# A change to a kernel

A Trainium2 kernel in raw Bass. Each change is traced through the code before it is run; then its result is given, and at the end why.

## The inputs

From the reference program:

~~~python
kernel_name = 'mk_gnn_preln_d4_gnn_r8_a684e5'
~~~

The reference program's inputs, by name, type and shape:

~~~text
x: float32 [12500, 32]
src: int32 [400000]
dst: int32 [400000]
edge_attr_16: float32 [400000, 16]
edge_weight: float32 [400000]
L0_gnn_W1f: float32 [80, 64]
L0_gnn_b1f: float32 [64]
L0_gnn_W2f: float32 [64, 32]
L0_gnn_b2f: float32 [32]
L0_gnn_W1b: float32 [80, 64]
L0_gnn_b1b: float32 [64]
L0_gnn_W2b: float32 [64, 32]
L0_gnn_b2b: float32 [32]
L0_gnn_W1n: float32 [64, 64]
L0_gnn_b1n: float32 [64]
L0_gnn_W2n: float32 [64, 32]
L0_gnn_b2n: float32 [32]
L2_gnn_eps: float32 [1]
L3_gnn_W1: float32 [32, 64]
L3_gnn_b1: float32 [64]
L3_gnn_W2: float32 [64, 32]
L3_gnn_b2: float32 [32]
~~~

## The kernel

This version passes the check below. Parts that the changes do not touch are left out, as marked.

~~~python
from contextlib import ExitStack
import numpy as np
import concourse.bass as bass
from concourse import mybir
F32 = mybir.dt.float32
BF16 = mybir.dt.bfloat16
I32 = mybir.dt.int32
ALU = mybir.AluOpType
ACT = mybir.ActivationFunctionType
AX = mybir.AxisListType.X
P = 128
TILES = 25
GROUP = P * TILES
CHUNK = 5
CHUNKS = TILES // CHUNK
COLS = CHUNK * P
BANK = 512
D = 32
DE = 16
H = 64
WINDOW = P - DE
LANES = 125
# ... lines 23 to 30 stand in the diff
    PER = n_nodes // LANES
    NG = n_edges // GROUP
    PAIRS = (NG - 1) // 2
    assert PER * LANES == n_nodes and NG * GROUP == n_edges and NG % 2 == 1 and NG <= P
    ROWS = -(-(n_nodes + SPAN) // P) * P
    FILL = ROWS // P
    NC = NG * CHUNKS
    SPANS = max(NC // SPAN_CHUNKS, 1)
    BLOCKS = -(-n_nodes // P)
    assert BLOCKS % 2 == 0 and BLOCKS * CHUNK <= BANK
    even = (NC - (SPANS - 1) * SPAN_CHUNKS) * COLS * P / n_nodes
    DEEP = int(-(-(even + 6.5 * even ** 0.5) // P))
    CAPACITY = DEEP * P
    STRIDE = CAPACITY * SPANS
    RECORDS = BLOCKS * STRIDE
# ... lines 46 to 48 left out
    def dram(name, shape, dt=F32):
        return nc.dram_tensor(name, shape, dt).ap()
# ... lines 51 to 59 left out
    pre_dst = dram("pre_dst", [n_nodes + P, P])
    bin_cols = dram("bin_cols", [NG, P, TILES])
    start_cols = dram("start_cols", [NG, P, TILES])
# ... lines 63 to 71 stand in the diff
    sums = [dram(f"sums{n}", [ROWS, w]) for n, w in enumerate(widths)]
    fwd_sum = dram("fwd_sum", [ROWS, D])
    fwd_general = dram("fwd_general", [ROWS, D])
    bwd_sum = dram("bwd_sum", [ROWS, D])
    ctx = ExitStack()
    with ctx:
        def sb(name, shape, dt=F32, c=ctx):
            return c.enter_context(nc.sbuf_tensor(name, shape, dt))
        def sem(name, c=ctx):
            return c.enter_context(nc.semaphore(name))
        def cleared(sems):
            with nc.Block() as block:
                @block.sync
                def _(sp):
                    for s in sems:
                        sp.sem_clear(s)
# ... lines 88 to 90 left out
        column = sb("column", [P, P])
        row_id = sb("row_id", [P, 1])
        before = sb("before", [P, P])
# ... lines 94 to 99 stand in the diff
        ones_f = sb("ones_f", [1, P])
        span_no = sb("span_no", [P, NC])
        keep = sb("keep", [1, NC])
        span_row = sb("span_row", [1, SPANS], I32)
        worst = sb("worst", [P, CHUNK])
# ... lines 105 to 109 left out
        class Chain:
            def __init__(self, eng, s):
                self.eng, self.s, self.n = eng, s, 0
            def __call__(self, ins):
# ... lines 114 to 120 stand in the diff
            ints = sb("ints", [P, SPAN], I32, c=c)
            column_f = sb("column_f", [P, SPAN], c=c)
            span_i = sb("span_i", [P, NC], I32, c=c)
            z_ready, filled, made, v = (sem(n) for n in ("z_ready", "filled", "made", "const_v"))
            IOTAS = 3 + (SPANS > 1)
            with nc.Block() as block:
                @block.vector
                def _(dve):
# ... lines 129 to 137 left out
                    dve.wait_ge(made, IOTAS)
                    step(nc.vector.tensor_copy(column_f[:, :], ints[:, :]))
# ... lines 140 to 145 stand in the diff
                    step(nc.vector.memset(gather_parts[:, :], 0.0))
                    for n in range(PARTS):
# ... lines 148 to 162 left out
                def _(sp):
# ... lines 164 to 167 left out
                    tails = [(pre_dst[n_nodes:n_nodes + P], P)] + [(t[n_nodes:BLOCKS * P], D) for t in feats] * (BLOCKS * P > n_nodes)
                    for t, w in tails:
# ... lines 170 to 176 stand in the diff
            src_i, dst_i = (big(n, dt=I32) for n in ("src_i", "dst_i"))
# ... lines 178 to 182 left out
            place = sb("place", [NG, P, TILES, 2], c=c)
# ... lines 184 to 402 left out
        def row_group(table, g, first=0, count=TILES):
# ... lines 404 to 412 left out
        def merge_steps(dve, s, count, cols, row, same, earlier, twin, away, to_row, rest=6):
            def add(ins, n):
                ins.then_inc(s, 1)
                dve.wait_ge(s, count + n)
# ... lines 417 to 496 left out
        def weighted_sum(tag, table, total, weights):
            with ExitStack() as c:
# ... lines 499 to 506 left out
                p_sum = [c.enter_context(nc.psum_tensor(f"{tag}_p{k}", [WINDOW, BANK], F32)) for k in range(2)]
                s_got = [sem(f"{tag}_got{k}") for k in range(2)]
                s_in, s_hot, s_summed, s_used, s_old = ([sem(f"{tag}_{n}{k}", c) for k in range(2)]
                                                       for n in ("in", "hot", "summed", "used", "old"))
# ... lines 511 to 526 stand in the diff
                    def _(sp):
                        def load(k, g, i):
                            sp.wait_ge(s_summed[k], i + 1)
                            sp.dma_start(src_i[k][:, :], at_group(a["src"], g)).then_inc(s_in[k], DMA)
                            sp.dma_start(local[k][:, :], at_group(local_cols, g)).then_inc(s_in[k], DMA)
                            sp.dma_start(wgt[k][:, :], at_group(weights, g)).then_inc(s_in[k], DMA)
                        def add_window(k, g, i):
                            base = fetch_base(sp, g)
                            rows = window_rows(sp, total, base)
                            sp.dma_start(old[k][:, :], rows).then_inc(s_old[k], DMA)
                            sp.wait_ge(s_used[k], i + 2)
# ... lines 538 to 572 stand in the diff
                        def gather(k, i):
                            pool.wait_ge(s_in[k], i * (LOADS * DMA) + LOADS * DMA)
                            pool.sem_inc(s_turn, 1)
# ... lines 576 to 586 left out
                    def _(dve):
                        def one_hot(k, i):
                            dve.wait_ge(s_in[k], i * (LOADS * DMA) + LOADS * DMA)
# ... lines 590 to 647 stand in the diff
                        def sum_group(k, i):
                            pe.wait_ge(s_got[k], i * (TILES * DMA) + TILES * DMA)
                            pe.wait_ge(s_hot[k], i * 2 + 2)
                            pe.wait_ge(s_used[k], i + 1)
                            for t in range(TILES):
                                last = nc.tensor.matmul(p_sum[k][:, 0:D], hot[k][:, t, :], got[k][:, t, :],
# ... lines 654 to 666 stand in the diff
                            pe.sem_inc(s_count, RING)
                            for k in range(2):
# ... lines 669 to 676 stand in the diff
                                        count_block(k, i * 2 + k)
                            if BOTH < PAIRS:
                                with pe.Fori(BOTH, PAIRS) as i:
                                    for k in range(2):
# ... lines 681 to 688 stand in the diff
                parts = sb(f"{tag}_parts", [P, BLOCKS, SPLIT], BF16, c=c)
                piece = [sb(f"{tag}_piece{q}", [P, PIECE, SPAN], BF16, c=c) for q in range(PIECES)]
                wide = sb(f"{tag}_wide", [SPLIT, SPAN], c=c)
# ... lines 692 to 695 left out
                p_node = c.enter_context(nc.psum_tensor(f"{tag}_p_node", [P, BANK], F32))
# ... lines 697 to 772 left out
        def edge_mlp(pe, n, w1, hot_t_chunk, gathered, p_hidden, p_flow, hidden, w2, b2, s_hidden, s_relu, s_flow):
# ... lines 774 to 783 left out
            for t in range(CHUNK):
                last = nc.tensor.matmul(p_flow[:, t * 2 * D:(t + 1) * 2 * D], hidden[:, t * P:(t + 1) * P], w2[:, :],
# ... lines 786 to 791 stand in the diff
            src_i = [sb(f"e_src_i{k}", [P, TILES], I32, c=c) for k in range(2)]
# ... lines 793 to 799 left out
            ranked = sb("e_ranked", [P, CHUNK, BLOCKS], c=c)
            rank = sb("e_rank", [P, CHUNK], c=c)
# ... lines 802 to 811 stand in the diff
            old = [sb(f"e_old{k}", [WINDOW, D], c=c) for k in range(2)]
            new = [sb(f"e_new{k}", [WINDOW, D], c=c) for k in range(2)]
            p_hidden = c.enter_context(nc.psum_tensor("e_p_hidden", [P, 2, BANK], F32))
            p_flow = c.enter_context(nc.psum_tensor("e_p_flow", [P, BANK], F32))
            p_rank = c.enter_context(nc.psum_tensor("e_p_rank", [P, BANK], F32))
            p_carry = c.enter_context(nc.psum_tensor("e_p_carry", [1, BANK], F32))
            p_sum = [c.enter_context(nc.psum_tensor(f"e_p_sum{k}", [WINDOW, BANK], F32)) for k in range(2)]
            s_in, s_got, s_used, s_old = ([sem(f"e_{n}{k}", ctx if n == "got" else c) for k in range(2)]
# ... lines 820 to 828 stand in the diff
            top, held = sb("e_top", [1, 1], c=c), sb("e_held", [1, 1], c=c)
            s_fits, s_turn_v, s_worst_in = (sem(f"e_{n}", c) for n in ("fits", "worst_step", "worst_in"))
            WEIGHTS = 4 + 2 * (2 + CHUNK)
            with nc.Block() as block:
# ... lines 833 to 880 left out
                def _(pool):
# ... lines 882 to 885 left out
                    def group(k, i, following):
# ... lines 887 to 889 left out
                        for m in range(CHUNKS):
                            if following is not None:
                                for t in range(m * CHUNK, (m + 1) * CHUNK):
# ... lines 893 to 910 stand in the diff
                            gather(0, t)
# ... lines 912 to 917 left out
                        for q in range(2):
                            pool.wait_ge(s_recs[q], ((NC + 1 - q) // 2) * (CHUNK * DMA))
                    when_fast(pool, fast)
                @block.vector
# ... lines 922 to 927 stand in the diff
                        q = j % 2
                        part = slice(m * CHUNK, (m + 1) * CHUNK)
                        count = [0]
                        def add(ins):
                            count[0] += 1
                            ins.then_inc(s_step, 1)
                            dve.wait_ge(s_step, n * STEPS + count[0])
                        dve.wait_ge(s_summed, n + 1)
                        nc.vector.tensor_tensor(own[q][:, :, :], column[:, 0:BLOCKS].unsqueeze(1).to_broadcast([P, CHUNK, BLOCKS]),
                                                bins[k][:, part].unsqueeze(2).to_broadcast([P, CHUNK, BLOCKS]), ALU.is_equal).then_inc(s_step, 1)
                        nc.vector.tensor_scalar(hot_t[k][0:WINDOW, part, :], local_row[k][0:WINDOW, part, :],
                                                row_id[0:WINDOW, 0:1], None, ALU.is_equal).then_inc(s_step, 1)
# ... lines 940 to 947 stand in the diff
                        add(nc.vector.tensor_tensor(ranked[:, :, :], p_rank[:, 0:CHUNK * BLOCKS].rearrange("p (t b) -> p t b", t=CHUNK),
                                                    own[q][:, :, :], ALU.mult))
# ... lines 950 to 953 left out
                        add(nc.vector.tensor_scalar(slot[:, :], slot[:, :], at, None, ALU.add))
                        add(nc.vector.tensor_scalar(away[:, :], slot[:, :], -1.0, spare_record[:, 0:1], ALU.mult, ALU.add))
# ... lines 956 to 962 stand in the diff
                        nc.vector.tensor_tensor(new[k][:, :], p_sum[k][:, 0:D], old[k][:, :], ALU.add).then_inc(s_used[k], 1)
                    def fast():
# ... lines 965 to 971 left out
                                add_old(k, i)
# ... lines 973 to 978 stand in the diff
                    step = Chain(dve, s_fits)
                    dve.wait_ge(s_worst_in, 2 * DMA)
# ... lines 981 to 986 left out
                def _(act):
                    act.wait_ge(s_w, WEIGHTS * DMA)
                    def chunk(k, m, i):
# ... lines 990 to 995 left out
                        for bank, (t0, t1) in enumerate(BANKS):
                            last = nc.scalar.activation(hidden[:, t0 * P:t1 * P], p_hidden[:, bank, 0:(t1 - t0) * P], ACT.Relu,
                                                        bias=b1[:, 0:1])
                        last.then_inc(s_relu, 1)
# ... lines 1000 to 1008 stand in the diff
                                    chunk(k, m, i)
                        for m in range(CHUNKS):
# ... lines 1011 to 1013 left out
                def _(pe):
                    pe.wait_ge(s_w, WEIGHTS * DMA)
                    pe.wait_ge(s_const, 2)
                    def chunk(k, m, i):
# ... lines 1018 to 1030 left out
                        for t in range(CHUNK):
                            last = nc.tensor.matmul(p_carry[:, 0:BLOCKS], ones[:, 0:1], own[q][:, t, :], start=False, stop=t == CHUNK - 1)
                        last.then_inc(s_ranked, 1)
                        first = m * CHUNK
# ... lines 1035 to 1041 stand in the diff
                        for t in range(CHUNK):
                            last = nc.tensor.matmul(p_sum[k][:, 0:D], hot[q][:, t, :], flow[:, t, :],
# ... lines 1044 to 1050 left out
                    def fast():
# ... lines 1052 to 1054 left out
                            group(0, i)
                            group(1, i)
# ... lines 1057 to 1069 stand in the diff
            g_ints = [sb(f"g_int{n}", [P, CHUNK], I32, c=c) for n in range(2)]
            g_cols = [sb(f"g_col{n}", [P, CHUNK], c=c) for n in range(2)]
            got = [sb(f"g_got{n}", [P, CHUNK, P], c=c) for n in range(2)]
# ... lines 1073 to 1077 left out
            flow = sb("g_flow", [P, CHUNK, 2 * D], c=c)
            merged = [sb(f"g_merged{n}", [P, CHUNK, D], c=c) for n in range(2)]
            b1, w2, b2 = sb("g_b1", [P, 1], c=c), sb("g_w2", [P, 2 * D], c=c), sb("g_b2", [1, CHUNK, 2 * D], c=c)
            p_hidden = c.enter_context(nc.psum_tensor("g_p_hidden", [P, 2, BANK], F32))
            p_flow = c.enter_context(nc.psum_tensor("g_p_flow", [P, BANK], F32))
# ... lines 1083 to 1089 stand in the diff
            g_loads = 7
            half = BLOCKS // 2
            WEIGHTS = 2 + 2 * (2 + CHUNK)
            with nc.Block() as block:
                @block.sync
                def _(sp):
# ... lines 1096 to 1111 stand in the diff
                        for n, w1 in enumerate((a["L0_gnn_W1f"], a["L0_gnn_W1b"])):
                            sp.dma_start(w_e[WINDOW:P, n * H:(n + 1) * H], w1[2 * D:2 * D + DE]).then_inc(g_w, DMA)
# ... lines 1114 to 1159 left out
                def _(dve):
                    def fast():
                        with dve.Fori(0, half) as i:
# ... lines 1163 to 1170 stand in the diff
                        nc.vector.memset(w2[:, :], 0.0).then_inc(g_zeroed, 1)
                        with dve.Fori(0, NG) as g:
                            for m in range(CHUNKS):
# ... lines 1174 to 1178 left out
                                for d in range(2):
                                    nc.vector.tensor_copy(merged[d][:, :, :], p_merged[:, d * CHUNK * D:(d + 1) * CHUNK * D].rearrange(
                                        "p (t f) -> p t f", t=CHUNK)).then_inc(g_copied, 1)
                    both_paths(dve, all_fit, fast, general)
# ... lines 1183 to 1193 stand in the diff
                            act.wait_ge(g_hidden, n + 1)
                            for bank, (t0, t1) in enumerate(BANKS):
# ... lines 1196 to 1203 left out
                def _(pe):
# ... lines 1205 to 1216 stand in the diff
                        with pe.Fori(0, NC) as n:
# ... lines 1218 to 1225 left out
                            for d in range(2):
                                for t in range(CHUNK):
                                    at = (d * CHUNK + t) * D
                                    last = nc.tensor.matmul(p_merged[:, at:at + D], same[d][:, t, :], flow[:, t, (1 - d) * D:(2 - d) * D],
# ... lines 1230 to 1236 stand in the diff
            b2 = sb("b2n", [LANES, D], c=c)
            p_in, v = sem("part_in"), sem("part_v")
# ... lines 1239 to 1275 left out
        def node_step(tag, constants, kept, ops, roots, total, width=D):
# ... lines 1277 to 1376 left out
~~~

## The check

Each version is built for the chip and then run in the instruction-level simulator with its race detector on. The run must end, and the outputs must be finite and agree with the reference within bounds. A version can fail by a data race, a semaphore race, a deadlock, NaN or inf, wrong values, a read of memory that it has not written, or a refusal by the build. The simulator fills memory that was never written with NaN and refuses most reads of bytes that still belong to an earlier tile.

## Change 1, to the kernel above

~~~diff
--- before.py
+++ after.py
@@ -23,8 +23,9 @@
 EPS = 1e-5
 SPAN = 512
 SPAN_CHUNKS = 5 * CHUNKS
-REC = D + 2
 PARTS = 3
+REC = PARTS * D + 2
+WORDS = REC // 2
 SPLIT = PARTS * D + 1
 DMA = 16
 def build(nc, a, out, n_nodes, n_edges):
@@ -63,9 +64,10 @@
     place_cols = dram("place_cols", [NG, P, TILES, 2])
     chunk_ends = [dram(f"chunk_{n}", [NG, CHUNKS]) for n in ("low", "high")]
     chunk_base = dram("chunk_base", [NG, CHUNKS])
-    records = dram("records", [RECORDS + P, REC])
+    records = dram("records", [RECORDS + P, WORDS])
     HALVES = [(0, SPANS // 2), (SPANS // 2, SPANS)] if SPANS > 1 else [(0, 1)]
     counts = [dram(f"counts{lo}", [hi - lo, P, BLOCKS, SPAN], BF16) for lo, hi in HALVES]
+    local_table = dram("local_table", [BLOCKS, P, DEEP * SPANS * 2])
     worst_rank = dram("worst_rank", [P, CHUNK])
     feats = [dram(f"feats{n}", [BLOCKS * P, D]) for n in range(4)]
     widths = [D, D + 1, D, D]
@@ -94,6 +96,7 @@
         spare = sb("spare", [P, 1])
         spare_record = sb("spare_record", [P, 1])
         column_b = sb("column_b", [P, SPAN], BF16)
+        column_s = sb("column_s", [P, P], BF16)
         gather_parts = sb("gather_parts", [SPLIT, D + 1])
         behind = sb("behind", [P, P], BF16)
         ones = sb("ones", [P, P], BF16)
@@ -114,7 +117,7 @@
                 self.n += 1
                 ins.then_inc(self.s, 1)
                 self.eng.wait_ge(self.s, self.n)
-        empty = sb("empty", [P, 1, STRIDE // P * REC])
+        empty = sb("empty", [P, 1, STRIDE // P * REC], BF16)
         emptied = sem("emptied")
         with ExitStack() as c:
             zero = sb("zero", [P, FILL * (D + 1)], c=c)
@@ -140,6 +143,7 @@
                     step(nc.vector.tensor_scalar(column_b[:, :], column_f[:, :], -SPAN / 2, None, ALU.add))
                     step(nc.vector.tensor_copy(span_no[:, :], span_i[:, :]))
                     step(nc.vector.tensor_copy(column[:, :], ints[:, 0:P]))
+                    step(nc.vector.tensor_copy(column_s[:, :], ints[:, 0:P]))
                     step(nc.vector.tensor_copy(row_id[:, :], spare.ap().bitcast(I32)))
                     step(nc.vector.tensor_scalar(before[:, :], column[:, :], row_id[:, 0:1], None, ALU.is_lt))
                     step(nc.vector.tensor_scalar(identity[:, :], column[:, :], row_id[:, 0:1], None, ALU.is_equal))
@@ -170,7 +174,7 @@
                         sp.dma_start(t, zero[0:t.shape[0], 0:w]).then_inc(filled, DMA)
                     sp.wait_ge(filled, DMA * (len(tables) + len(tails)))
                     sp.dma_start(records[0:RECORDS].rearrange("(p b r) c -> p b (r c)", p=P, b=BLOCKS),
-                                 empty[:, 0:1, :].to_broadcast([P, BLOCKS, STRIDE // P * REC])).then_inc(emptied, DMA)
+                                 empty.ap().bitcast(F32).to_broadcast([P, BLOCKS, STRIDE // P * WORDS])).then_inc(emptied, DMA)
         with ExitStack() as c:
             def big(name, shape=(NG, P, TILES), dt=F32):
                 return sb(name, list(shape), dt, c=c)
@@ -511,16 +515,18 @@
                 s_stored, s_turn = sem(f"{tag}_stored", c), sem(f"{tag}_turn", c)
                 BIN = DEEP * SPANS
                 RING = 5 if SPANS % 5 == 0 else 2
-                rec = [sb(f"{tag}_rec{k}", [P, DEEP, SPANS, REC], c=c) for k in range(1)] * 2
-                from_hot = [sb(f"{tag}_from_hot{k}", [P, DEEP, SPANS, P], BF16, c=c) for k in range(1)] * 2
+                place = [sb(f"{tag}_place{k}", [P, DEEP, SPANS, 2], c=c) for k in range(2)]
+                place_b = [sb(f"{tag}_place_b{k}", [P, DEEP, SPANS, 2], BF16, c=c) for k in range(2)]
+                from_hot = [sb(f"{tag}_from_hot{k}", [P, DEEP, SPANS, P], BF16, c=c) for k in range(2)]
                 to_hot = [sb(f"{tag}_to_hot{r}", [P, DEEP, SPAN], BF16, c=c) for r in range(RING)]
                 counted = [sb(f"{tag}_counted{k}", [P, SPANS, SPAN], BF16, c=c) for k in range(2)]
                 p_count = [c.enter_context(nc.psum_tensor(f"{tag}_p_count{r}", [P, BANK], F32)) for r in range(RING)]
-                s_rec, s_from, s_to, s_count, s_copied, s_kept, s_kept_free = (
-                    sem(f"{tag}_{n}", c) for n in ("rec", "from", "to", "count", "copied", "kept", "kept_free"))
+                s_place, s_kept = ([sem(f"{tag}_{n}{k}", c) for k in range(2)] for n in ("place", "kept"))
+                s_from, s_to, s_count, s_copied = (sem(f"{tag}_{n}", c) for n in ("from", "to", "count", "copied"))
                 g_sync, g_gpsimd, g_vector, g_tensor, g_scalar, g_stage = general_sum(c, tag, table, total, D, weights)
                 half = BLOCKS // 2
                 assert half <= PAIRS or n_nodes < 12500
+                KEPT = len(HALVES) * DMA
                 BOTH = min(half, PAIRS)
                 with nc.Block() as block:
                     @block.sync
@@ -538,35 +544,29 @@
                             sp.dma_start(rows, new[k][:, :]).then_inc(s_stored, DMA)
                             sp.wait_ge(s_stored, (g + 1) * DMA)
                             sp.sem_inc(s_turn, 1)
-                        def load_block(b):
-                            sp.wait_ge(s_count, b * SPANS + RING)
-                            sp.dma_start(rec[0][:, :, :, :].rearrange("p d s c -> p d (s c)"),
-                                         records[bass.ds(b * STRIDE, STRIDE)].rearrange("(d p s) c -> p d (s c)", d=DEEP, p=P)).then_inc(s_rec, DMA)
-                        def keep_block(k, b):
-                            sp.wait_ge(s_copied, b * SPANS + (SPANS + RING))
-                            for table, (lo, hi) in zip(counts, HALVES):
-                                sp.dma_start(table[:, :, bass.ds(b, 1), :].rearrange("s p o n -> p (s o) n"), counted[k][:, lo:hi, :]).then_inc(s_kept, DMA)
-                            sp.wait_ge(s_kept, b * (len(HALVES) * DMA) + len(HALVES) * DMA)
-                            sp.sem_inc(s_kept_free, 1)
+                        def load_block(k, b, turn):
+                            sp.wait_ge(s_to, (turn + 1) * SPANS)
+                            table = local_table[b] if isinstance(b, int) else local_table[bass.ds(b % BLOCKS, 1)].rearrange("o p n -> (o p) n")
+                            sp.dma_start(place[k][:, :, :, :].rearrange("p d s w -> p (d s w)"), table).then_inc(s_place[k], DMA)
                         def fast():
                             load(0, 0, 0)
+                            load_block(0, 0, 0)
                             with sp.Fori(0, BOTH) as i:
                                 for k in range(2):
-                                    load_block(i * 2 + k)
                                     load(1 - k, i * 2 + (k + 1), i + k)
+                                    load_block(1 - k, i * 2 + (k + 1), i * 2 + (k + 1))
                                     add_window(k, i * 2 + k, i)
-                                    keep_block(k, i * 2 + k)
                             if BOTH < half:
                                 with sp.Fori(BOTH, half) as i:
                                     for k in range(2):
-                                        load_block(i * 2 + k)
-                                        keep_block(k, i * 2 + k)
+                                        load_block(1 - k, i * 2 + (k + 1), i * 2 + (k + 1))
                             if BOTH < PAIRS:
                                 with sp.Fori(BOTH, PAIRS) as i:
                                     for k in range(2):
                                         load(1 - k, i * 2 + (k + 1), i + k)
                                         add_window(k, i * 2 + k, i)
                             add_window(0, NG - 1, PAIRS)
+                            sp.wait_ge(s_place[0], (half + 1) * DMA)
                         both_paths(sp, all_fit, fast, lambda: g_sync(sp))
                     @block.gpsimd
                     def _(pool):
@@ -590,58 +590,71 @@
                             nc.vector.tensor_tensor(
                                 hot[k][:, :, :], column[:, 0:WINDOW].unsqueeze(1).to_broadcast([P, TILES, WINDOW]),
                                 local[k][:, :].unsqueeze(2).to_broadcast([P, TILES, WINDOW]), ALU.is_equal).then_inc(s_hot[k], 1)
-                            dve.wait_ge(s_hot[k], i * 2 + 1)
-                            nc.vector.tensor_tensor(
-                                hot[k][:, :, :], hot[k][:, :, :],
-                                wgt[k][:, :].unsqueeze(2).to_broadcast([P, TILES, WINDOW]), ALU.mult).then_inc(s_hot[k], 1)
+                        def weigh(k, i):
+                            dve.wait_ge(s_got[k], i * (TILES * DMA) + TILES * DMA)
+                            nc.vector.tensor_tensor(got[k][:, :, :], got[k][:, :, :],
+                                                    wgt[k][:, :].unsqueeze(2).to_broadcast([P, TILES, D]), ALU.mult).then_inc(s_hot[k], 1)
                         def add_old(k, i):
                             dve.wait_ge(s_summed[k], i + 2)
                             dve.wait_ge(s_old[k], i * DMA + DMA)
                             nc.vector.tensor_tensor(new[k][:, :], p_sum[k][:, 0:D], old[k][:, :], ALU.add).then_inc(s_used[k], 1)
-                        def one_hot_block(k, b):
-                            dve.wait_ge(s_rec, b * DMA + DMA)
+                        def one_hot_block(k, b, turn):
+                            dve.wait_ge(s_place[k], turn * DMA + DMA)
+                            dve.wait_ge(s_count, b * SPANS + RING)
+                            nc.vector.tensor_copy(place_b[k][:, :, :, :], place[k][:, :, :, :]).then_inc(s_from, 1)
+                            dve.wait_ge(s_from, b * 2 + 1)
                             nc.vector.tensor_tensor(
-                                from_hot[0][:, :, :, :].rearrange("p d s e -> p (d s) e"), column[:, :].unsqueeze(1).to_broadcast([P, BIN, P]),
-                                rec[0][:, :, :, D:D + 1].rearrange("p d s o -> p (d s) o").to_broadcast([P, BIN, P]), ALU.is_equal).then_inc(s_from, 1)
+                                from_hot[k][:, :, :, :].rearrange("p d s e -> p (d s) e"), column_s[:, :].unsqueeze(1).to_broadcast([P, BIN, P]),
+                                place_b[k][:, :, :, 0:1].rearrange("p d s o -> p (d s) o").to_broadcast([P, BIN, P]), ALU.is_equal).then_inc(s_from, 1)
                             for s in range(SPANS):
                                 dve.wait_ge(s_count, b * SPANS + (s + 1))
                                 for d in range(DEEP):
                                     last = nc.vector.tensor_scalar(to_hot[(k * SPANS + s) % RING][:, d, :], column_b[:, :],
-                                                                   rec[0][:, d, s, D + 1:D + 2], None, ALU.is_equal)
+                                                                   place[k][:, d, s, 1:2], None, ALU.is_equal)
                                 last.then_inc(s_to, 1)
                         def fast():
+                            dve.sem_inc(s_to, 2 * SPANS)
                             for k in range(2):
                                 dve.sem_inc(s_used[k], 1)
                             one_hot(0, 0)
                             with dve.Fori(0, BOTH) as i:
                                 for k in range(2):
+                                    weigh(k, i)
                                     one_hot(1 - k, i + k)
-                                    one_hot_block(k, i * 2 + k)
+                                    one_hot_block(k, i * 2 + k, i)
                                     add_old(k, i)
                             if BOTH < half:
                                 with dve.Fori(BOTH, half) as i:
                                     for k in range(2):
-                                        one_hot_block(k, i * 2 + k)
+                                        one_hot_block(k, i * 2 + k, i)
                             if BOTH < PAIRS:
                                 with dve.Fori(BOTH, PAIRS) as i:
                                     for k in range(2):
+                                        weigh(k, i)
                                         one_hot(1 - k, i + k)
                                         add_old(k, i)
+                            weigh(0, PAIRS)
                             add_old(0, PAIRS)
                         both_paths(dve, all_fit, fast, lambda: g_vector(dve))
                     @block.scalar
                     def _(act):
-                        def copy_block(k, b):
-                            act.wait_ge(s_kept_free, b + 1)
+                        def copy_block(k, b, turn):
+                            act.wait_ge(s_kept[k], turn * KEPT + KEPT)
                             for s in range(SPANS):
                                 act.wait_ge(s_count, b * SPANS + (s + 1 + RING))
                                 nc.scalar.activation(counted[k][:, s, :], p_count[(k * SPANS + s) % RING][:, :], ACT.Copy).then_inc(s_copied, 1)
+                            act.wait_ge(s_copied, b * SPANS + (SPANS + RING))
+                            for table, (lo, hi) in zip(counts, HALVES):
+                                act.dma_start(table[:, :, bass.ds(b, 1), :].rearrange("s p o n -> p (s o) n"), counted[k][:, lo:hi, :]).then_inc(s_kept[k], DMA)
                         def fast():
-                            act.sem_inc(s_kept_free, 2)
                             act.sem_inc(s_copied, RING)
+                            for k in range(2):
+                                act.sem_inc(s_kept[k], KEPT)
                             with act.Fori(0, half) as i:
                                 for k in range(2):
-                                    copy_block(k, i * 2 + k)
+                                    copy_block(k, i * 2 + k, i)
+                            for k in range(2):
+                                act.wait_ge(s_kept[k], (half + 1) * KEPT)
                         both_paths(act, all_fit, fast, lambda: g_scalar(act))
                     @block.tensor
                     def _(pe):
@@ -654,13 +667,13 @@
                                                         start=t == 0, stop=t == TILES - 1)
                             last.then_inc(s_summed[k], 1)
                         def count_block(k, b):
-                            pe.wait_ge(s_from, b + 1)
+                            pe.wait_ge(s_from, b * 2 + 2)
                             for s in range(SPANS):
                                 r = (k * SPANS + s) % RING
-                                pe.wait_ge(s_to, b * SPANS + (s + 1))
+                                pe.wait_ge(s_to, b * SPANS + (s + 1 + 2 * SPANS))
                                 pe.wait_ge(s_copied, b * SPANS + (s + 1))
                                 for d in range(DEEP):
-                                    last = nc.tensor.matmul(p_count[r][:, :], from_hot[0][:, d, s, :], to_hot[r][:, d, :],
+                                    last = nc.tensor.matmul(p_count[r][:, :], from_hot[k][:, d, s, :], to_hot[r][:, d, :],
                                                             start=d == 0, stop=d == DEEP - 1)
                                 last.then_inc(s_count, 1)
                         def fast():
@@ -669,8 +682,8 @@
                                 pe.sem_inc(s_summed[k], 1)
                             with pe.Fori(0, BOTH) as i:
                                 for k in range(2):
+                                    sum_group(k, i)
                                     count_block(k, i * 2 + k)
-                                    sum_group(k, i)
                             if BOTH < half:
                                 with pe.Fori(BOTH, half) as i:
                                     for k in range(2):
@@ -681,8 +694,8 @@
                                         sum_group(k, i)
                             sum_group(0, PAIRS)
                         both_paths(pe, all_fit, fast, lambda: g_tensor(pe))
-                cleared([*s_in, *s_hot, *s_summed, *s_used, *s_old, s_stored, s_turn, s_rec, s_from, s_to, s_count, s_copied,
-                         s_kept, s_kept_free, *g_stage])
+                cleared([*s_in, *s_hot, *s_summed, *s_used, *s_old, s_stored, s_turn, *s_place, *s_kept, s_from, s_to,
+                         s_count, s_copied, *g_stage])
         def counted_sum(tag, table, total, width):
             with ExitStack() as c:
                 feat = sb(f"{tag}_feat", [P, BLOCKS, D], c=c)
@@ -786,6 +799,7 @@
                                         start=False, stop=t == CHUNK - 1)
             last.then_inc(s_flow, 1)
         with ExitStack() as c:
+            SLOTS = CHUNKS
             w_e = [sb(f"e_w1{k}", [P, P], c=c) for k in range(2)]
             hot_t = [sb(f"e_hot_t{k}", [P, TILES, P], c=c) for k in range(2)]
             local_row = [sb(f"e_local_row{k}", [P, TILES, P], BF16, c=c) for k in range(2)]
@@ -802,10 +816,11 @@
             slot = sb("e_slot", [P, CHUNK], c=c)
             away = sb("e_away", [P, CHUNK], c=c)
             carry = sb("e_carry", [1, BLOCKS], BF16, c=c)
-            to_row = [sb(f"e_to_row{k}", [P, CHUNK], I32, c=c) for k in range(2)]
+            to_row = [sb(f"e_to_row{k}", [P, CHUNK], I32, c=c) for k in range(SLOTS)]
             hidden = sb("e_hidden", [P, COLS], c=c)
             flow = sb("e_flow", [P, CHUNK, D], c=c)
-            rec = [sb(f"e_rec{k}", [P, CHUNK, REC], c=c) for k in range(2)]
+            rec = [sb(f"e_rec{k}", [P, CHUNK, REC], BF16, c=c) for k in range(SLOTS)]
+            bwd = [sb(f"e_bwd{k}", [P, CHUNK, D], c=c) for k in range(2)]
             b1 = sb("e_b1", [P, 1], c=c)
             w2 = sb("e_w2", [P, 2 * D], c=c)
             b2 = sb("e_b2", [1, CHUNK, 2 * D], c=c)
@@ -820,9 +835,9 @@
                                            for n in ("in", "got", "used", "old"))
             s_recs = [sem(f"e_recs{q}") for q in range(2)]
             (s_w, s_const, s_hot_t, s_step, s_hidden, s_relu, s_flow, s_flowed, s_summed, s_ranked, s_carried, s_sent,
-             s_stored, s_turn, s_worst) = (sem(f"e_{n}", c) for n in (
+             s_stored, s_turn, s_worst, s_split) = (sem(f"e_{n}", c) for n in (
                  "weights", "const", "hot_t", "step", "hidden", "relu", "flow", "flowed", "summed", "ranked", "carried",
-                 "sent", "stored", "turn", "worst"))
+                 "sent", "stored", "turn", "worst", "split"))
             LOADS = 8
             STEPS = 11
             worst_row = sb("e_worst_row", [1, P * CHUNK], c=c)
@@ -893,18 +908,18 @@
                                     gather(1 - k, t)
                             j = k * CHUNKS + m
                             n = i * (2 * CHUNKS) + j
-                            pool.wait_ge(s_flowed, n + 1)
                             pool.wait_ge(s_step, n * STEPS + STEPS)
+                            pool.wait_ge(s_split, n * 3 + 6)
                             if not isinstance(n, int) or n:
                                 pool.wait_ge(s_recs[(j + 1) % 2], (i * CHUNKS + (j + 1) // 2) * (CHUNK * DMA))
                             pool.sem_inc(s_turn, 1)
                             for t in range(CHUNK):
                                 nc.gpsimd.indirect_dma_start(
-                                    out=records, out_offset=bass.IndirectOffsetOnAxis(ap=to_row[j % 2][:, t:t + 1], axis=0),
-                                    in_=rec[j % 2][:, t, :], in_offset=None).then_inc(s_recs[j % 2], DMA)
+                                    out=records, out_offset=bass.IndirectOffsetOnAxis(ap=to_row[j % SLOTS][:, t:t + 1], axis=0),
+                                    in_=rec[j % SLOTS].ap().bitcast(F32)[:, t, :], in_offset=None).then_inc(s_recs[j % 2], DMA)
                             pool.sem_inc(s_sent, 1)
                     def fast():
-                        pool.sem_inc(s_sent, 1)
+                        pool.sem_inc(s_sent, SLOTS - 1)
                         pool.wait_ge(emptied, DMA)
                         pool.wait_ge(s_in[0], LOADS * DMA)
                         for t in range(TILES):
@@ -922,6 +937,16 @@
                 def _(dve):
                     nc.vector.memset(w2[:, :], 0.0).then_inc(s_const, 1)
                     nc.vector.memset(carry[:, :], 0.0).then_inc(s_const, 1)
+                    nc.vector.memset(bwd[1][:, :, :], 0.0).then_inc(s_const, 1)
+                    nc.vector.memset(rec[SLOTS - 1][:, :, :], 0.0).then_inc(s_const, 1)
+                    def split(j, n):
+                        flows, parts = bwd[(j - 1) % 2], rec[(j - 1) % SLOTS]
+                        dve.wait_ge(s_flowed, n + 1)
+                        nc.vector.tensor_tensor(flows[:, :, :], flows[:, :, :], parts[:, :, 0:D], ALU.subtract).then_inc(s_split, 1)
+                        dve.wait_ge(s_split, n * 3 + 1)
+                        nc.vector.tensor_copy(parts[:, :, D:2 * D], flows[:, :, :]).then_inc(s_split, 1)
+                        dve.wait_ge(s_split, n * 3 + 2)
+                        nc.vector.tensor_tensor(parts[:, :, 2 * D:3 * D], flows[:, :, :], parts[:, :, D:2 * D], ALU.subtract).then_inc(s_split, 1)
                     def chunk(k, m, i):
                         j = k * CHUNKS + m
                         n = i * (2 * CHUNKS) + j
@@ -940,8 +965,9 @@
                         nc.vector.tensor_tensor(hot[q][:, :, :], column[:, 0:WINDOW].unsqueeze(1).to_broadcast([P, CHUNK, WINDOW]),
                                                 local[k][:, part].unsqueeze(2).to_broadcast([P, CHUNK, WINDOW]), ALU.is_equal).then_inc(s_step, 1)
                         dve.wait_ge(s_sent, n + 1)
-                        nc.vector.tensor_copy(rec[q][:, :, D:REC], places[k][:, part, :]).then_inc(s_step, 1)
+                        nc.vector.tensor_copy(rec[j % SLOTS][:, :, PARTS * D:REC], places[k][:, part, :]).then_inc(s_step, 1)
                         count[0] = 4
+                        split(j, n)
                         dve.wait_ge(s_ranked, n + 1)
                         dve.wait_ge(s_step, n * STEPS + 4)
                         shape = [P, CHUNK, BLOCKS]
@@ -956,7 +982,7 @@
                         add(nc.vector.scalar_tensor_tensor(out=away[:, :], in0=rank[:, :], scalar=float(CAPACITY), in1=away[:, :],
                                                            op0=ALU.is_ge, op1=ALU.mult))
                         nc.vector.tensor_tensor(worst[:, :], worst[:, :], rank[:, :], ALU.max).then_inc(s_turn_v, 1)
-                        add(nc.vector.tensor_tensor(to_row[q][:, :], slot[:, :], away[:, :], ALU.add))
+                        add(nc.vector.tensor_tensor(to_row[j % SLOTS][:, :], slot[:, :], away[:, :], ALU.add))
                     def add_old(k, i):
                         dve.wait_ge(s_summed, (i * 2 + (k + 1)) * CHUNKS + 2)
                         dve.wait_ge(s_old[k], i * DMA + DMA)
@@ -973,6 +999,7 @@
                         dve.wait_ge(s_in[0], (PAIRS + 1) * LOADS * DMA)
                         for m in range(CHUNKS):
                             chunk(0, m, PAIRS)
+                        split(CHUNKS, NC)
                         add_old(0, PAIRS)
                     when_fast(dve, fast)
                     dve.sem_inc(s_worst, 1)
@@ -1000,9 +1027,12 @@
                         act.wait_ge(s_flow, n + 1)
                         flows = p_flow[:, 0:CHUNK * 2 * D].rearrange("p (t f) -> p t f", t=CHUNK)
                         nc.scalar.activation(flow[:, :, :], flows[:, :, 0:D], ACT.Relu)
+                        nc.scalar.activation(bwd[j % 2][:, :, :], flows[:, :, D:2 * D], ACT.Relu)
                         act.wait_ge(s_sent, n + 1)
-                        nc.scalar.activation(rec[j % 2][:, :, 0:D], flows[:, :, D:2 * D], ACT.Relu).then_inc(s_flowed, 1)
+                        nc.scalar.activation(rec[j % SLOTS][:, :, 0:D], flows[:, :, D:2 * D], ACT.Relu).then_inc(s_flowed, 1)
                     def fast():
+                        act.wait_ge(s_const, 4)
+                        act.sem_inc(s_flowed, 1)
                         with act.Fori(0, PAIRS) as i:
                             for k in range(2):
                                 for m in range(CHUNKS):
@@ -1035,7 +1065,7 @@
                         pe.wait_ge(s_step, n * STEPS + 2)
                         edge_mlp(pe, n, w_e[k], lambda t0, t1: flat(hot_t[k][:, first + t0:first + t1, :]),
                                  [lambda t: got[k][:, first + t, :]], p_hidden, p_flow, hidden, w2, b2, s_hidden, s_relu, s_flow)
-                        pe.wait_ge(s_flowed, n + 1)
+                        pe.wait_ge(s_flowed, n + 2)
                         pe.wait_ge(s_step, n * STEPS + 3)
                         if m == 0:
                             pe.wait_ge(s_used[k], i + 1)
@@ -1057,13 +1087,16 @@
                         group(0, PAIRS)
                     when_fast(pe, fast)
             cleared([*s_in, *s_used, *s_old, s_w, s_const, s_hot_t, s_step, s_hidden, s_relu, s_flow, s_flowed, s_summed,
-                     s_ranked, s_carried, s_sent, s_stored, s_turn, s_worst, s_fits, s_turn_v, s_worst_in])
+                     s_ranked, s_carried, s_sent, s_stored, s_turn, s_worst, s_split, s_fits, s_turn_v, s_worst_in])
         with ExitStack() as c:
             BIN = DEEP * SPANS
-            rec = [sb(f"s_rec{k}", [P, DEEP, SPANS, REC], c=c) for k in range(2)]
-            hot = [sb(f"s_hot{k}", [P, DEEP, SPANS, P], c=c) for k in range(2)]
+            rec = [sb(f"s_rec{k}", [P, DEEP, SPANS, REC], BF16, c=c) for k in range(2)]
+            hot = [sb(f"s_hot{k}", [P, DEEP, SPANS, P], BF16, c=c) for k in range(2)]
+            local = [sb(f"s_local{k}", [P, DEEP, SPANS, 2], c=c) for k in range(2)]
+            wide = sb("s_wide", [PARTS * D, P], c=c)
             total = [sb(f"s_total{k}", [P, D], c=c) for k in range(2)]
-            p_total = [c.enter_context(nc.psum_tensor(f"s_p_total{k}", [P, BANK], F32)) for k in range(2)]
+            p_wide = [c.enter_context(nc.psum_tensor(f"s_p_wide{k}", [PARTS * D, BANK], F32)) for k in range(2)]
+            p_total = c.enter_context(nc.psum_tensor("s_p_total", [P, BANK], F32))
             w_e = sb("g_w1", [P, P], c=c)
             hot_t = sb("g_hot_t", [P, CHUNK, P], c=c)
             g_rows = [sb(f"g_row{n}", [P, CHUNK, P], c=c) for n in range(2)]
@@ -1083,7 +1116,9 @@
             p_merged = c.enter_context(nc.psum_tensor("g_p_merged", [P, BANK], F32))
             s_in = [sem(f"s_in{k}", c) for k in range(2)]
             g_got, g_added = ([sem(f"g_{n}{d}") for d in range(2)] for n in ("got", "added"))
-            s_hot, s_total, s_taken, s_stored = (sem(f"s_{n}", c) for n in ("hot", "total", "taken", "stored"))
+            s_hot, s_total, s_taken, s_local, s_wide, s_copied = (
+                sem(f"s_{n}", c) for n in ("hot", "total", "taken", "local", "wide", "copied"))
+            s_stored = [sem(f"s_stored{k}", c) for k in range(2)]
             g_w, g_step, g_relu, g_flow, g_flowed, g_copied, g_free, g_turn = (
                 sem(f"g_{n}", c) for n in ("weights", "step", "relu", "flow", "flowed", "copied", "free", "turn"))
             g_in, g_zeroed, g_merged, g_hidden = s_in[0], s_hot, s_total, s_taken
@@ -1096,16 +1131,22 @@
                     def block_records(b):
                         return records[bass.ds(b * STRIDE, STRIDE)].rearrange("(d p s) c -> p d (s c)", d=DEEP, p=P)
                     def fast():
+                        def slot(k):
+                            return rec[k].ap().bitcast(F32).rearrange("p d s c -> p d (s c)")
                         for k in range(2):
-                            sp.dma_start(rec[k][:, :, :, :].rearrange("p d s c -> p d (s c)"),
-                                         records[k * STRIDE:(k + 1) * STRIDE].rearrange("(d p s) c -> p d (s c)", d=DEEP, p=P)).then_inc(s_in[k], DMA)
+                            sp.dma_start(slot(k), records[k * STRIDE:(k + 1) * STRIDE].rearrange("(d p s) c -> p d (s c)", d=DEEP, p=P)).then_inc(s_in[k], DMA)
                         with sp.Fori(0, half) as i:
                             for k in range(2):
+                                sp.wait_ge(s_local, i * 2 + (k + 1))
+                                sp.wait_ge(s_wide, i * 2 + (k + 1))
+                                following = (i * 2 + (k + 2)) % BLOCKS
+                                sp.dma_start(slot(k), block_records(following)).then_inc(s_in[k], DMA)
                                 sp.wait_ge(s_taken, i * 2 + (k + 1))
-                                sp.dma_start(bwd_sum[bass.ds((i * 2 + k) * P, P)], total[k][:, :]).then_inc(s_stored, DMA)
-                                following = (i * 2 + (k + 2)) % BLOCKS
-                                sp.dma_start(rec[k][:, :, :, :].rearrange("p d s c -> p d (s c)"), block_records(following)).then_inc(s_in[k], DMA)
-                        sp.wait_ge(s_stored, BLOCKS * DMA)
+                                sp.dma_start(bwd_sum[bass.ds((i * 2 + k) * P, P)], total[k][:, :]).then_inc(s_stored[k], DMA)
+                                sp.dma_start(local_table[bass.ds(i * 2 + k, 1)].rearrange("o p n -> (o p) n"),
+                                             local[k][:, :, :, :].rearrange("p d s w -> p (d s w)")).then_inc(s_stored[k], DMA)
+                        for k in range(2):
+                            sp.wait_ge(s_stored[k], (BLOCKS + 2) * DMA)
                         for k in range(2):
                             sp.wait_ge(s_in[k], (half + 1) * DMA)
                     def general():
@@ -1163,8 +1204,9 @@
                             for k in range(2):
                                 dve.wait_ge(s_in[k], i * DMA + DMA)
                                 nc.vector.tensor_tensor(
-                                    hot[k][:, :, :, :].rearrange("p d s e -> p (d s) e"), column[:, :].unsqueeze(1).to_broadcast([P, BIN, P]),
-                                    rec[k][:, :, :, D:D + 1].rearrange("p d s o -> p (d s) o").to_broadcast([P, BIN, P]), ALU.is_equal).then_inc(s_hot, 1)
+                                    hot[k][:, :, :, :].rearrange("p d s e -> p (d s) e"), column_s[:, :].unsqueeze(1).to_broadcast([P, BIN, P]),
+                                    rec[k][:, :, :, PARTS * D:PARTS * D + 1].rearrange("p d s o -> p (d s) o").to_broadcast([P, BIN, P]),
+                                    ALU.is_equal).then_inc(s_hot, 1)
                     def general():
                         nc.vector.memset(hot_t[0:WINDOW, :, :], 0.0).then_inc(g_zeroed, 1)
                         nc.vector.memset(w_e[0:WINDOW, :], 0.0).then_inc(g_zeroed, 1)
@@ -1183,11 +1225,17 @@
                 @block.scalar
                 def _(act):
                     def fast():
+                        for k in range(2):
+                            act.sem_inc(s_stored[k], 2 * DMA)
                         with act.Fori(0, half) as i:
                             for k in range(2):
+                                act.wait_ge(s_in[k], i * DMA + DMA)
+                                act.wait_ge(s_stored[k], i * (2 * DMA) + 2 * DMA)
+                                nc.scalar.activation(local[k][:, :, :, :], rec[k][:, :, :, PARTS * D:REC], ACT.Copy).then_inc(s_local, 1)
+                                act.wait_ge(s_wide, i * 2 + (k + 1))
+                                nc.scalar.activation(wide[:, :], p_wide[k][:, 0:P], ACT.Copy).then_inc(s_copied, 1)
                                 act.wait_ge(s_total, i * 2 + (k + 1))
-                                nc.scalar.activation(total[k][:, :], p_total[k][:, 0:D], ACT.Copy).then_inc(s_taken, 1)
-                                act.wait_ge(s_stored, i * (2 * DMA) + (k + 1) * DMA)
+                                nc.scalar.activation(total[k][:, :], p_total[:, 0:D], ACT.Copy).then_inc(s_taken, 1)
                     def general():
                         act.wait_ge(g_w, WEIGHTS * DMA)
                         with act.Fori(0, NC) as n:
@@ -1205,12 +1253,15 @@
                     def fast():
                         with pe.Fori(0, half) as i:
                             for k in range(2):
+                                pe.wait_ge(s_in[k], i * DMA + DMA)
                                 pe.wait_ge(s_hot, i * 2 + (k + 1))
                                 for t in range(BIN):
                                     d, s = divmod(t, SPANS)
-                                    last = nc.tensor.matmul(p_total[k][:, 0:D], hot[k][:, d, s, :], rec[k][:, d, s, 0:D],
+                                    last = nc.tensor.matmul(p_wide[k][:, 0:P], rec[k][:, d, s, 0:PARTS * D], hot[k][:, d, s, :],
                                                             start=t == 0, stop=t == BIN - 1)
-                                last.then_inc(s_total, 1)
+                                last.then_inc(s_wide, 1)
+                                pe.wait_ge(s_copied, i * 2 + (k + 1))
+                                nc.tensor.matmul(p_total[:, 0:D], wide[:, :], gather_parts[0:PARTS * D, 0:D], start=True, stop=True).then_inc(s_total, 1)
                     def general():
                         pe.wait_ge(g_w, WEIGHTS * DMA)
                         pe.wait_ge(g_zeroed, 3)
@@ -1230,7 +1281,7 @@
                                                             start=True, stop=True)
                             last.then_inc(g_merged, 1)
                     both_paths(pe, all_fit, fast, general)
-            cleared([*s_in, s_hot, s_total, s_taken, s_stored, g_w, g_step, g_relu, g_flow, g_flowed, g_copied, g_free, g_turn])
+            cleared([*s_in, s_hot, s_total, s_taken, *s_stored, s_local, s_wide, s_copied, g_w, g_step, g_relu, g_flow, g_flowed, g_copied, g_free, g_turn])
         with ExitStack() as c:
             both = sb("both", [LANES, PER, 2 * D], c=c)
             part = [sb(f"part{n}", [LANES, PER, D], c=c) for n in range(3)]
~~~

### Trace

1. Inventory, in diff order.
   - Constants: `REC` becomes 3·32+2 = 98 and `WORDS` 49.
   - `records` rows become 49 fp32 words; `local_table` is new DRAM; `column_s` is new bf16; `empty` becomes bf16, bitcast to F32 for its DMA.
   - weighted_sum: `rec` gives way to `place`/`place_b`, `from_hot` becomes two tiles, and `s_place[k]`/`s_kept[k]` replace `s_rec`, `s_kept`, `s_kept_free`. Weights move from `hot` onto `got`, Scalar issues the stores of `counted`, and PE runs `sum_group` first.
   - Edge phase: `rec` and `to_row` have 5 slots; `bwd` has 2; `split` and `s_split` are new; `s_flowed` starts at 1 and `s_sent` at 4.
   - Block-sum phase: bf16 `rec`/`hot`, new `local`, `wide`, `p_wide`, a single `p_total`, and `s_stored[k]`, `s_local`, `s_wide`, `s_copied`.

2. Shapes. A bf16 tile with last dim 98 bitcasts to 49 words, matching `records` and `STRIDE // P * WORDS`. `slot(k)` is [P, DEEP, SPANS·49], the same as `block_records`. Each row starts at a multiple of 196 bytes, so fp32 alignment holds. Two finite bf16 halves cannot form a NaN word.

3. Do the indices survive bf16? `column_s` holds 0..127. The second place value is compared with `column_b`, which spans -256..255; bf16 is exact on integers through 256. The fill value of `empty` is on a left-out line.

4. Edge split counts. `act.sem_inc(s_flowed, 1)` makes `dve.wait_ge(s_flowed, n + 1)` mean that chunk n-1 is finished. Trip n=0 uses `bwd[1]` and `rec[4]`, both memset; act increments only after `act.wait_ge(s_const, 4)`, so the reads follow completed memsets. At n=1 the slots are `bwd[0]`, `rec[0]`, those of chunk 0. At the loop seam j=0 gives 1 and 4, matching j=9 (9%2=1, 9%5=4). The tail `split(CHUNKS, NC)` uses `bwd[0]`, `rec[4]`, which are chunk j=4. Each step inside waits 3n+1, then 3n+2, so no same-engine read goes unwaited.

5. Does Pool read a record too early? Chunk n needs splits 0..n+1, that is 3(n+2) = 3n+6, exactly `n * 3 + 6`. The place columns come under `n * STEPS + STEPS`, and act's columns are ordered through `s_flowed` into `split`.

6. Slot reuse. `s_sent` is 4 plus issued chunks, so `n + 1` means chunk n-4 was issued. Issue is not completion, but Pool's `s_recs` wait before chunk n-4 covers completion of n-5, the former owner of slot n%5. `to_row` is written after the same wait.

7. Act writes `bwd[j % 2]` before its `s_sent` wait. Could the split of chunk n-2 still be using it? Act first waits `s_flow >= n+1`; PE reaches that after `s_step >= n*STEPS+2`, and Vector issues those steps after split n-1, which handled chunk n-2. Vector is FIFO, and that chain orders the overwrite.

8. Deadlock at a group end. Vector sits in `add_old` until PE sums the last chunk n; that needs act n, then `s_sent >= n+1`, then Pool chunk n-4, then split n-3, already done. Pool at chunk n needs split n+1, in the next group's first chunk; before it Vector needs loads and act n, and the next group's gathers were issued earlier in the same Pool iteration. No cycle appears in the printed lines. PE's `n + 2` for `s_flowed` matches the offset. Waits in the left-out sync and PE lines cannot be checked.

9. Block-sum phase, trip i=0, k=0. Vector makes `hot`, PE accumulates out [96,128] in `p_wide[0]`, act copies `wide`, PE multiplies with `gather_parts[0:96, 0:D]`, and act copies `total`. K=96 matches on both operands, in fp32. Printed banks are 2+1+2+1+1 = 7 of 8.

10. Its hazards. Reload of `rec[k]` waits `s_local` (act) and `s_wide` (PE, itself after Vector via `s_hot`), so all three readers are done. The next `wide` write follows act's wait on `s_total`. The next `p_total` write follows a later `s_copied`, which act raises after copying `total`. `p_wide[k]` is rewritten two turns later, past an earlier `s_copied`. `s_stored[k]` starts at 32, gains 32 per turn, and ends at 32+32·half = (BLOCKS+2)·16, as sync waits.

11. `local_table` holds (d, s, 2) per partition, written from `local` and read into `place` with the same flattening. Every block row is stored and awaited before that phase ends.

12. weighted_sum loads. `s_to` starts at 2S. `load_block` for b waits (b+1)S, reached when block b-2 has finished reading `place[k]`; b=0 and b=1 pass at once. The final load is turn BLOCKS, wrapped to row 0, and `(half + 1) * DMA` on `s_place[0]` counts turns 0, 2, …, BLOCKS. PE's `+ 2 * SPANS` matches. `s_from` rises by two per block, so `b * 2 + 1` and `b * 2 + 2` are exact.

13. The removed wait on `s_count` before loading moved to Vector: `b * SPANS + RING` means PE finished all earlier blocks, stricter than two `from_hot` tiles need. Can it stall? PE runs block b-1 after `sum_group`, whose `weigh` Vector has already issued; act frees PSUM independently. It progresses for k=0 and k=1 with SPANS=25, RING=5, and also with RING=2.

14. Weights. `one_hot(k)` raises `s_hot[k]` to 2i+1 and `weigh(k)` to 2i+2, as PE expects. `weigh` waits all TILES·16 of `s_got`; `wgt` was covered by the `s_in` wait in `one_hot`. Reload of `wgt`, and hence the next gather into `got`, waits `s_summed[k]`. The tail `weigh(0, PAIRS)` precedes the last add.

15. Stores on Scalar. Act waits its own `s_copied` completions before the DMA, and reuse of `counted[k]` waits `turn * KEPT + KEPT`, with initial KEPT. The end wait is (half+1)·KEPT. Scalar may start plain DMAs, as the Trainium skill's DMA page says.

16. Space: weighted_sum changes by 512+24-256-136 = +144 bytes per BIN. The edge phase gains a few KiB; its full total cannot be formed from printed lines. Equal tile and semaphore names have a precedent in `e_old0`.

17. Forecast: a pass. The riskiest new access is act's early write of `bwd`, closed by PE's `s_step` wait ahead of `s_flow`. Remaining doubt is in unseen waits on the renumbered semaphores and in unseen space.

Verdict before the run: it passes the check (chance of passing: 79 in 100).

### Result

The version passed the check.

## Why change 1 passed

A near version failed with a semaphore race:

~~~text
SemaphoreRace: Activation (I-4635) waits for semaphore $159 s_stored >= 96, which can be met by SP (I-3559) (incremented it to 80), SP (I-3564) (incremented it to 96) and also by SP (I-3564) (incremented it to 96), SP (I-3585) (incremented it to 112): on hardware the wait may pass after either.
~~~

From that version to this one (the hunks that bear on the fault; one other is left out):

~~~diff
--- before.py
+++ after.py
@@ -1117,6 +1117,7 @@
             s_in = [sem(f"s_in{k}", c) for k in range(2)]
             g_got, g_added = ([sem(f"g_{n}{d}") for d in range(2)] for n in ("got", "added"))
-            s_hot, s_total, s_taken, s_stored, s_local, s_wide, s_copied = (
-                sem(f"s_{n}", c) for n in ("hot", "total", "taken", "stored", "local", "wide", "copied"))
+            s_hot, s_total, s_taken, s_local, s_wide, s_copied = (
+                sem(f"s_{n}", c) for n in ("hot", "total", "taken", "local", "wide", "copied"))
+            s_stored = [sem(f"s_stored{k}", c) for k in range(2)]
             g_w, g_step, g_relu, g_flow, g_flowed, g_copied, g_free, g_turn = (
                 sem(f"g_{n}", c) for n in ("weights", "step", "relu", "flow", "flowed", "copied", "free", "turn"))
@@ -1142,8 +1143,9 @@
                                 sp.dma_start(slot(k), block_records(following)).then_inc(s_in[k], DMA)
                                 sp.wait_ge(s_taken, i * 2 + (k + 1))
-                                sp.dma_start(bwd_sum[bass.ds((i * 2 + k) * P, P)], total[k][:, :]).then_inc(s_stored, DMA)
+                                sp.dma_start(bwd_sum[bass.ds((i * 2 + k) * P, P)], total[k][:, :]).then_inc(s_stored[k], DMA)
                                 sp.dma_start(local_table[bass.ds(i * 2 + k, 1)].rearrange("o p n -> (o p) n"),
-                                             local[k][:, :, :, :].rearrange("p d s w -> p (d s w)")).then_inc(s_stored, DMA)
-                        sp.wait_ge(s_stored, (2 * BLOCKS + 4) * DMA)
+                                             local[k][:, :, :, :].rearrange("p d s w -> p (d s w)")).then_inc(s_stored[k], DMA)
+                        for k in range(2):
+                            sp.wait_ge(s_stored[k], (BLOCKS + 2) * DMA)
                         for k in range(2):
                             sp.wait_ge(s_in[k], (half + 1) * DMA)
@@ -1224,9 +1226,10 @@
                 def _(act):
                     def fast():
-                        act.sem_inc(s_stored, 4 * DMA)
+                        for k in range(2):
+                            act.sem_inc(s_stored[k], 2 * DMA)
                         with act.Fori(0, half) as i:
                             for k in range(2):
                                 act.wait_ge(s_in[k], i * DMA + DMA)
-                                act.wait_ge(s_stored, i * (4 * DMA) + (k + 1) * (2 * DMA))
+                                act.wait_ge(s_stored[k], i * (2 * DMA) + 2 * DMA)
                                 nc.scalar.activation(local[k][:, :, :, :], rec[k][:, :, :, PARTS * D:REC], ACT.Copy).then_inc(s_local, 1)
                                 act.wait_ge(s_wide, i * 2 + (k + 1))
~~~

The place where the near version broke is act's reuse of `local[k]` and `total[k]` while their stores may still be reading them. The line that holds is `act.wait_ge(s_stored[k], i * (2 * DMA) + 2 * DMA)` on a semaphore per slot. Sync adds to `s_stored[k]` again only after `s_taken` for that turn, which act raises after this wait. So the only outstanding increments are the two stores of the slot's previous turn, and the target is their full sum.

The near version had one `s_stored`, starting at 64. Block 0's two stores take it to 96 and block 1's to 128. At i=1, k=0 act waited for 1·64 + 32 = 96. Block 1's stores need only `s_taken` of 2, raised by a copy that act issues before this wait, so they can be in flight too. The message says 96 can be met by I-3559 with I-3564, or by I-3564 with I-3585: likely block 0's pair, or one of it plus block 1's first. Act could then overwrite slot 0 under an unfinished store.

The message reports this case, and the Trainium skill's DMA page states the rule: two DMAs in flight sharing a semaphore can fill each other's count, so each slot needs its own. Damage on a chip: not run.

The trace in hindsight. The forecast was right. Step 10 decided the dangerous spot, but only by arithmetic: 32+32·half equals (BLOCKS+2)·16. The near version's final wait, (2·BLOCKS+4)·16, balanced as well, so a matching total does not separate the two; whether an increment that the wait does not count is ordered after neither the wait nor the counted increments does, and the trace never asked it. Step 17 named the `bwd` write as riskiest, and passed over the store semaphore. Steps 3, 8 and 16 rested partly on left-out lines: the fill of `empty`, unseen sync and PE waits, and the space total. The pass settles these doubts for the simulator and the build.

To carry over. When double-buffered slots are stored by DMAs in flight together, ask of each wait which outstanding increments can reach its count, besides whether the totals balance. A semaphore per slot, with its next increments gated behind the wait, closes the question.
